# A change to a kernel

A Trainium2 kernel in raw Bass. Each change is traced through the code before it is run; then its result is given, and at the end why.

## The inputs

From the reference program:

~~~python
kernel_name = 'mk_cond_resid_d4_seqx_r4_4c448d'
~~~

The reference program's inputs, by name, type and shape:

~~~text
x: float32 [4, 512, 256]
itok_B_0_8: int32 [4]
itok_B_0_7: int32 [4]
itok_B_0_2: int32 [4]
L0_cond_W1: float32 [10, 256, 64]
L0_cond_b1: float32 [10, 64]
L0_cond_W2: float32 [10, 64, 256]
L0_cond_b2: float32 [10, 256]
L0_cond_gamma: float32 [10, 256]
L0_cond_beta: float32 [10, 256]
L1_cond_weight: float32 [8, 256, 256]
L1_cond_bias: float32 [8, 256]
L2_cond_expert_wi: float32 [4, 256, 1024]
L2_cond_expert_wo: float32 [4, 1024, 256]
L2_cond_share_wi: float32 [3, 256, 1024]
L2_cond_share_wo: float32 [3, 1024, 256]
L2_cond_gate_vecs: float32 [3, 4]
L2_cond_gate_w1: float32 [1024, 256]
L2_cond_gate_w2: float32 [256, 4]
L3_cond_W1: float32 [256, 64]
L3_cond_b1: float32 [64]
L3_cond_v: float32 [64]
~~~

## The kernel

This version passes the check below. Parts that the changes do not touch are left out, as marked.

~~~python
from contextlib import ExitStack
import concourse.bass as bass
from concourse import mybir
ALU = mybir.AluOpType
ACT = mybir.ActivationFunctionType
AX = mybir.AxisListType
F32 = mybir.dt.float32
F32R = mybir.dt.float32r
BF16 = mybir.dt.bfloat16
I32 = mybir.dt.int32
P = 128
NEG = -1e30
LN_EPS = 1e-5
GATE_TEMP = 0.1
class Steps:
    def __init__(self, sem, names, first=0):
        self.sem, self.names, self.first = sem, names.split(), first
    def at(self, i, name):
        return i * len(self.names) + (self.names.index(name) + 1 - self.first * len(self.names))
# ... lines 20 to 25 left out
):
    B, S, D = x.shape
    KD = D // P
    R = S // P
    A = L0_W1.shape[2]
    F = L2_share_wi.shape[2]
    CH = F // P
    NETS = 2 + L2_share_wi.shape[0]
    NG = NETS - 1
# ... lines 35 to 37 left out
    AHEAD = 3
    HALVES = 2 * NETS
    HP = CH // 4
    NT = L2_gate_vecs.shape[0]
# ... lines 42 to 48 stand in the diff
    HB = 3
    LAG = HB - 1
    NET_AT = (2, 0, 1, 3, 4)
    GROUP_AT = (0, 1, 1, 2, 3)
    GROUP_FIRST = (0, CH, 3 * CH, 4 * CH)
    GROUP_END = (CH, 3 * CH, 4 * CH, 5 * CH)
    GATE_OF = (1, 0, 2, 3)
    GROUP_BANKS = ((1, 0), (2, 0), (1, 0), (2, 0))
    LATE_TSUM = SLOTS - CH
# ... lines 58 to 64 stand in the diff
        def psum(name, shape):
            return ctx.enter_context(nc.psum_tensor(name, shape, F32))
        def sem(name):
            return ctx.enter_context(nc.semaphore(name))
        def f32(ap):
            return ap.bitcast(F32)
        ident = sb("ident", [P, P])
# ... lines 72 to 74 left out
        G = 32
# ... lines 76 to 95 left out
        att_w = sb("att_w", [P, KD, A])
        att_w_st = sb("att_w_st", [P, KD, 2 * A], F32R)
        att_b = sb("att_b", [A, 1])
# ... lines 99 to 105 stand in the diff
        ONE_HI, ONE_LO = A, A + G
        w2b = sb("w2b", [ONE_HI + 1, D])
        w2, b2 = w2b[0:A], w2b
        w2_hi = sb("w2_hi", [2 * A, D], F32R)
# ... lines 110 to 112 left out
        beta = sb("beta", [P, KD])
        subj_w = sb("subj_w", [P, KD, D])
        subj_wT_hi = sb("subj_wT_hi", [P, KD, D], F32R)
        subj_wT_lo = sb("subj_wT_lo", [P, KD, D], F32R)
        subj_b = sb("subj_b", [P, KD])
        xbT = sb("xbT", [P, KD, S])
# ... lines 119 to 121 left out
        norm = sb("norm", [P, R, D])
        stats = sb("stats", [P, R, 6])
# ... lines 124 to 126 left out
        mean = sb("mean", [P, R])
        mean_gap = sb("mean_gap", [P, R])
        var_eps = sb("var_eps", [P, R])
        rstd = sb("rstd", [P, R])
        x1T = sb("x1T", [P, KD, S])
        next_x2T = sb("next_x2T", [P, KD, S])
        opT_hi = sb("opT_hi", [P, KD, S], F32R)
        opT_lo = sb("opT_lo", [P, KD, S], F32R)
        x2T_hi = sb("x2T_hi", [P, KD, S], F32R)
        x2T_lo = sb("x2T_lo", [P, KD, S], F32R)
        raw_wi = sb("raw_wi", [P, 2, KD, F // 2])
        raw_wo = sb("raw_wo", [P, 2, CH // 2, D])
# ... lines 139 to 142 left out
        hid_hi = sb("hid_hi", [P, HB, S], F32R)
        hid_lo = sb("hid_lo", [P, HB, S], F32R)
# ... lines 145 to 157 left out
        att_split = sb("att_split", [2 * A, S], F32R)
# ... lines 159 to 190 left out
        den = sb("den", [P, R])
        rden = sb("rden", [P, R])
        den_late = sb("den_late", [P, R])
# ... lines 194 to 206 stand in the diff
            sem("zeros_ready"), sem("const_ready"), sem("const_step"), sem("rel_ready"), sem("att_w_ready"))
        par_step, par_exp_done, mix_ready = sem("par_step"), sem("par_exp_done"), sem("mix_ready")
        x2_hi_ready, x2_lo_ready = sem("x2_hi_ready"), sem("x2_lo_ready")
        w_hi_ready, w_lo_ready, end_wo_lo_ready = sem("w_hi_ready"), sem("w_lo_ready"), sem("end_wo_lo_ready")
        hid_done, hid_hi_ready, hid_lo_ready = sem("hid_done"), sem("hid_hi_ready"), sem("hid_lo_ready")
        net_chunk_done = sem("net_chunk_done")
# ... lines 213 to 225 stand in the diff
        c_pe = Steps(sem("c_pe"), "gate_row rows0 rows1 att score_row tsum out0 out1 out2 out3")
        c_act = Steps(sem("c_act"), "gate_exp x3hi0 x3hi1 rows0 rows1 att_below att edge wgt exp tsum_hi")
        c_dve = Steps(sem("c_dve"), "gate_hi gate_lo gate_scores gate_max gate_rec gates comb00 comb10 comb01 comb11 comb02 comb12 comb03 comb13 x3lo0 x3lo1 mask "
                                    "val_hi val_lo att_sum att_hi att_lo diag score_col prefix max1 suffix tops top below sel own bias max2 edge_hi edge_lo arg "
                                    "wgt_hi phi plo wgt_lo tsum_lo den0 rden0 out0 out1 den1 rden1 out2 out3")
        e_pe = Steps(sem("e_pe"), "gate_h logits att0 att1 score_row0 score_row1 rows0 rows1 score_col tsum out0 out1 out2 out3")
        e_act = Steps(sem("e_act"), "last0 gate_h gate_exp gated0 gated1 att0 att1 rows0 rows1 score_col edge wgt0 wgt_hi0 exp0 tsum exp1 wgt1 wgt_hi1 late2 late3")
        e_dve = Steps(sem("e_dve"), "mask gate_max gate_rec gates comb0 comb1 comb2 comb3 mid last10 last11 ones prefix0 prefix1 suffix1 suffix0 "
                                    "tops top below sel max10 own max20 bias arg0 max11 max21 arg1 late_den0 late_rden0 late_den1 late_rden1 tsum_lo "
                                    "late0 late1 den0 den1 rden0 out0 out1 den2 den3 rden1 out2 out3")
        e_pool = Steps(sem("e_pool"), "comb0 comb1 wgt_lo0 wgt_lo1 late2 late3")
# ... lines 237 to 279 left out
        def adapted_bank(r):
            return (ps_net[:, 0], ps_net[:, 1], ps_hid[:, 0], ps_hid[:, 1])[r][:, 0:D]
        def side_by_side(weights):
            return weights[:, :, 0:A], weights[:, :, A:2 * A]
        def set_bias_row(v, dve, here, done):
            one = slice(ONE_HI, ONE_HI + 1)
            done(v.tensor_copy(w2_lo[one], b2[one]))
            here("b2_hi")
            done(v.tensor_tensor(w2_lo[ONE_LO:ONE_LO + 1], b2[one], f32(w2_lo[one]), ALU.subtract))
        def store_rows(queue, i, tiles, src):
            queue.dma_start(out[bass.ds(i, 1), tiles.start * P:tiles.stop * P].rearrange("o (r p) d -> p (o r) d", p=P),
                         src[:, tiles]).then_inc(out_stored, 16)
# ... lines 292 to 313 stand in the diff
                sp.dma_start(gate_vecs[:], L2_gate_vecs.rearrange("(o t) e -> o (t e)", o=1).to_broadcast([P, NT * NE])).then_inc(small_in, 16)
                with nc.allow_non_contiguous_dma(reason="two vectors, one element to a partition"):
                    sp.dma_start(att_b[:], L3_b1.rearrange("(a o) -> a o", o=1)).then_inc(small_in, 16)
                    for part in (slice(0, A), slice(A, P)):
# ... lines 318 to 323 stand in the diff
                sp.dma_start(gate_w1[:], L2_gate_w1.rearrange("(c p) d -> p c d", p=P)).then_inc(gate_in, 16)
            def load_half(b, h, kind):
                slot, net, part = h % 2, NET_AT[h // 2], h % 2
                if not (isinstance(b, int) and b == 0 and h < 2):
                    sp.wait_ge(w_lo_ready, b * PAIRS + HP * (h - 1))
                cols = slice(part * (F // 2), (part + 1) * (F // 2))
                if net < 2:
                    e = bass.ds(kind + net, 1)
                    wi, wo = L2_expert_wi[e, :, cols], L2_expert_wo[e, cols]
                else:
                    wi, wo = L2_share_wi[net - 2:net - 1, :, cols], L2_share_wo[net - 2:net - 1, cols]
                sp.dma_start(raw_wi[:, slot], wi.rearrange("o (k p) f -> p (o k) f", p=P)).then_inc(raw_in[slot], 16)
                sp.dma_start(raw_wo[:, slot], wo.rearrange("o (c p) d -> p (o c) d", p=P)).then_inc(raw_in[slot], 16)
            def store(i, half):
                sp.wait_ge(c_dve.sem, c_dve.at(i, f"out{2 * half + 1}"))
                store_rows(sp, i, slice(2 * half, 2 * half + 2), out_rows)
            def batch(b, first, last):
                kind = None
# ... lines 342 to 351 stand in the diff
                            sp.wait_ge(gate_rows_in, 16 * done)
                        else:
# ... lines 354 to 369 stand in the diff
            batch(B - 1, False, True)
            sp.wait_ge(e_dve.sem, e_dve.at(0, "late1"))
            store_rows(sp, LATE, slice(0, 2), norm)
            sp.wait_ge(e_dve.sem, e_dve.at(0, "out1"))
            store_rows(sp, B - 1, slice(0, 2), out_rows)
            for t in (2, 3):
                sp.wait_ge(e_dve.sem, e_dve.at(0, f"out{t}"))
                store_rows(sp, B - 1, slice(t, t + 1), out_rows)
            sp.wait_ge(out_stored, 32 * B + 16)
        @block.tensor
        def _(pe):
            mm = nc.tensor.matmul
            def product(dst, pairs, before_lo=None, before_last_hi=None):
# ... lines 383 to 389 left out
                for t, (lh, _, _, rl) in enumerate(pairs):
                    last = mm(dst, lh, rl, start=False, stop=(t == len(pairs) - 1))
                return last
            def product_both(dst, weights, before_lo):
                for k in range(KD):
                    mm(dst, weights[:, k], opT_hi[:, k], start=(k == 0), stop=False)
                pe.wait_ge(*before_lo)
                for k in range(KD):
                    last = mm(dst, weights[:, k], opT_lo[:, k], start=False, stop=(k == KD - 1))
                return last
            def transpose_half(bank, src, h):
                for k in range(KD):
                    for r in range(R // 2):
# ... lines 403 to 414 stand in the diff
                for r in (2 * h, 2 * h + 1):
                    c = slice((r % 2) * D, (r % 2 + 1) * D)
                    rows = slice(r * P, (r + 1) * P)
                    mm(bank[:, c], hT_hi[:, rows], w2_lo[:], start=True, stop=False)
# ... lines 419 to 438 stand in the diff
                    product_both(ps_side[:, 0], w1_st, (a_dve.sem, a_dve.at(i, "xlo1"))).then_inc(a_pe.sem, 1)
                if slot == A_SLOT["adapt"]:
                    for t in range(2):
                        if t == 0:
                            pe.wait_ge(a_pool.sem, a_pool.at(i, "w2_lo"))
                            pe.wait_ge(a_act.sem, a_act.at(i, "hid_up"))
                            pe.wait_ge(a_dve.sem, a_dve.at(i, "hid_lo"))
# ... lines 446 to 457 stand in the diff
                    product(ps_side[:, o], [(subj_wT_hi[:, k, o * P:(o + 1) * P], subj_wT_lo[:, k, o * P:(o + 1) * P],
                                             opT_hi[:, k], opT_lo[:, k]) for k in range(KD)],
                            (a_dve.sem, a_dve.at(i, "x1lo1")), (a_act.sem, a_act.at(i, "x1hi1"))).then_inc(a_pe.sem, 1)
            def prologue():
                warm = ps_hid[:, 2]
                pe.wait_ge(zeros_ready, 1)
                keep_warm(WARM_XT, warm)
                pe.wait_ge(const_ready, 2)
                for h in range(2):
                    pe.wait_ge(x0_in[h], 16)
                    transpose_half(ps_side[:, h], x_rows, h).then_inc(p_pe.sem, 1)
                for h in range(2):
                    adapter_hidden(h)
# ... lines 471 to 477 stand in the diff
                pe.wait_ge(p_dve.sem, p_dve.at(0, "x1T0"))
                x2_part(0, 0)
                normalised_rows(1)
                x2_part(0, 1).then_inc(p_pe.sem, 1)
                pe.wait_ge(p_dve.sem, p_dve.at(0, "x1T1"))
                x2_part(1, 0)
                x2_part(1, 1).then_inc(p_pe.sem, 1)
                for q in range(2):
                    row_product(q, 0)
            def adapter_hidden(h):
                pe.wait_ge(p_act.sem, p_act.at(0, f"xT{h}"))
                if h == 0:
                    pe.wait_ge(w1_in, 16)
                for k in range(KD):
                    last = mm(ps_hid[0:A, h, 0:HS], w1[:, k], x1T[:, k, rows_half(h)], start=(k == 0), stop=(k == KD - 1))
                last.then_inc(p_pe.sem, 1)
            def adapted_rows(r):
                if r % 2 == 0:
                    if r == 2:
                        pe.wait_ge(p_act.sem, p_act.at(0, "hid0"))
                    mm(adapted_bank(r), ident[:], x_rows[:, r], start=True, stop=False)
                    pe.wait_ge(p_act.sem, p_act.at(0, f"hid{r // 2}"))
# ... lines 500 to 503 left out
                mm(adapted_bank(r), hT[:, tile_cols(r)], w2b[:], start=(r % 2 == 1), stop=True).then_inc(p_pe.sem, 1)
            def normalised_rows(h):
                pe.wait_ge(p_act.sem, p_act.at(0, f"xb{h}"))
                pe.wait_ge(p_dve.sem, p_dve.at(0, f"norm{h}"))
                pe.wait_ge(p_act.sem, p_act.at(0, f"norm{h}"))
                transpose_half(ps_side[:, h], norm, h).then_inc(p_pe.sem, 1)
# ... lines 510 to 514 left out
            def row_product(q, h):
                c, dst, rows = slice(q * P, (q + 1) * P), ps_hid[:, ring(0, q), rows_half(h)], rows_half(h)
# ... lines 517 to 531 left out
            def gate_columns():
                for o in range(KD):
                    cols, dst = slice(o * P, (o + 1) * P), ps_side[:, 0, o:o + 1]
# ... lines 535 to 549 left out
            def stage_c(slot, i):
                if slot == C_SLOT["gate"]:
                    pe.wait_ge(a_dve.sem, a_dve.at(i + 1, "x2T0"))
# ... lines 553 to 555 left out
                if 0 <= slot - C_SLOT["rows"] < 2:
                    t = slot - C_SLOT["rows"]
                    if t == 0:
                        pe.wait_ge(c_dve.sem, c_dve.at(i, "comb13"))
                    transpose_rows(t, ps_side[:, t]).then_inc(c_pe.sem, 1)
                if slot == C_SLOT["att"]:
                    pe.wait_ge(att_w_ready, 2)
# ... lines 563 to 573 stand in the diff
                    tile_sums(i)
                if 0 <= slot - C_SLOT["out"] < 2 and i != LATE:
                    t = 2 * (slot - C_SLOT["out"])
                    pooled((t, t + 1), i, "loop")
# ... lines 578 to 642 left out
            def first_product(b, q, first, halved):
# ... lines 644 to 651 left out
                for t, (pair, n, rows, cols) in enumerate(tiles):
                    w, c = pair % RING, slice(n * P, (n + 1) * P)
                    dst = ps_hid[:, ring(b, q), cols]
# ... lines 655 to 672 left out
            def second_product_halved(b, q):
                net, tiles, c = NG - 1, chunks(q, True), q % (CH // 2)
# ... lines 675 to 692 left out
            def second_product(b, q, first, halved):
                if halved and q >= SLOTS - CH:
                    return second_product_halved(b, q)
                net, slot = GROUP_AT[q // CH], ring(b, q)
# ... lines 697 to 699 left out
                for k in range(KD):
                    if opens:
                        bank_free(b, net, k)
                    cols, dst = slice(k * P, (k + 1) * P), ps_net[:, GROUP_BANKS[net][k]]
# ... lines 704 to 706 left out
                for k in range(KD):
                    cols, dst = slice(k * P, (k + 1) * P), ps_net[:, GROUP_BANKS[net][k]]
                    last = mm(dst, wo_hi[:, w, q % 2, cols], hid_lo[:, slot], start=False, stop=closes)
                last.then_inc(net_chunk_done, 1)
            def batch(b, first, last):
                for q in range(SLOTS):
                    first_product(b, q, first, last)
                    if not first and (not last or q < C_SLOT["out"] or q == LATE_TSUM):
                        stage_c(q, b - 1)
                    if not last:
                        stage_a(q, b + 1, not first)
                    if last and q == END_GATE:
# ... lines 719 to 724 stand in the diff
                        last_gates(q + 1)
                if last:
                    second_product(b, SLOTS - 1, first, last)
# ... lines 728 to 733 left out
        @block.scalar
        def _(act):
            fn = nc.scalar.activation
# ... lines 737 to 746 stand in the diff
                if slot == A_SLOT["hid"] + 1:
# ... lines 748 to 755 stand in the diff
                    fn(opT_hi[:, k], x1T[:, k], ACT.Copy).then_inc(a_act.sem, 1)
            def stage_c(slot, i):
                if slot == C_SLOT["logits"]:
                    act.wait_ge(c_dve.sem, c_dve.at(i, "gate_max"))
                    fn(gate_e[:], gate_logits[:], ACT.Exp, bias=neg_gmax[:], accum_out=gate_den[:]).then_inc(c_act.sem, 1)
                if slot == C_SLOT["x3_split"]:
                    for k in range(KD):
                        act.wait_ge(c_dve.sem, c_dve.at(i, f"comb{k}3"))
                        fn(opT_hi[:, k], x3T[:, k], ACT.Copy).then_inc(c_act.sem, 1)
                if 0 <= slot - C_SLOT["rows"] < 2:
                    t = slot - C_SLOT["rows"]
                    act.wait_ge(c_pe.sem, c_pe.at(i, f"rows{t}"))
                    fn(x3_rows[:, 2 * t:2 * t + 2].rearrange("p r d -> p (r d)"), ps_side[:, t], ACT.Copy).then_inc(c_act.sem, 1)
                if slot == C_SLOT["att"]:
                    act.wait_ge(c_pe.sem, c_pe.at(i, "att"))
                    fn(attT[:], ps_side[A:P, 0], ACT.Copy).then_inc(c_act.sem, 1)
# ... lines 772 to 850 left out
            def split_weights(b, p, free):
# ... lines 852 to 857 left out
                raw, net = raw_wo[:, half % 2, 2 * (p % HP):2 * (p % HP) + 2], NET_AT[half // 2]
# ... lines 859 to 873 left out
            def batch(b, first, last):
                for q in range(SLOTS):
# ... lines 876 to 880 left out
                    fn(hid_hi[:, ring(b, q)], ps_hid[:, ring(b, q)], ACT.Relu).then_inc(hid_hi_ready, 1)
# ... lines 882 to 903 left out
            def halves(bank):
                return bank.rearrange("p (k s) -> p k s", k=KD)
            for h in range(2):
                rows = slice(h * R // 2, (h + 1) * R // 2)
                act.dma_start(x_rows[:, rows], x[0:1, rows_half(h)].rearrange("o (r p) d -> p (o r) d", p=P)).then_inc(x0_in[h], 16)
# ... lines 909 to 921 stand in the diff
            def x_beta(h):
                for k in range(KD):
                    last = fn(xbT[:, k, rows_half(h)], halves(ps_side[:, h])[:, k], ACT.Identity, bias=beta[:, k:k + 1])
                last.then_inc(p_act.sem, 1)
            def normalise(h):
                act.wait_ge(p_pool.sem, p_pool.at(0, f"shift{h}"))
                r = 2 * h
                fn(norm[:, r], adapted_bank(r), ACT.Identity, bias=neg_shift[:, r:r + 1], scale=rstd[:, r:r + 1]).then_inc(p_act.sem, 1)
            def first_wi(p):
                fn(wi_hi[:, p], raw_wi[:, 0, :, 2 * p * P:2 * (p + 1) * P], ACT.Copy)
            def first_wo(p):
# ... lines 933 to 947 stand in the diff
            first_wo(1)
            act.wait_ge(subj_b_in, 16)
            for h in range(2):
                act.wait_ge(p_pe.sem, p_pe.at(0, f"y{h}"))
                for o in range(KD):
                    last = fn(x2T_hi[:, o, rows_half(h)], halves(ps_net[:, h])[:, o], ACT.Identity, bias=subj_b[:, o:o + 1])
# ... lines 954 to 963 left out
            store_rows(act, LATE, slice(2, 4), norm)
        @block.vector
        def _(dve):
            v = nc.vector
# ... lines 968 to 986 stand in the diff
                    v.scalar_tensor_tensor(out=hT[0:A], in0=ps_side[0:A, 0], scalar=b1[:], in1=hT[0:A],
                                           op0=ALU.add, op1=ALU.add).then_inc(a_dve.sem, 1)
                    here("hid_sum")
                    v.tensor_scalar(hT_hi[0:A], hT[0:A], 0.0, None, ALU.max).then_inc(a_dve.sem, 1)
                    here("hid_hi")
                    v.scalar_tensor_tensor(out=hT_both[A:P], in0=hT[0:A], scalar=0.0, in1=f32(hT_hi[0:A]),
# ... lines 993 to 1001 stand in the diff
                        v.tensor_tensor(norm[:, rows].rearrange("p r d -> p (r d)"), ps_side[:, t],
                                        x_rows[:, rows].rearrange("p r d -> p (r d)"), ALU.add).then_inc(a_dve.sem, 1)
                if slot == A_SLOT["stats"]:
# ... lines 1005 to 1016 stand in the diff
                        last = v.tensor_scalar(norm[:, r], norm[:, r], mean[:, r:r + 1], rstd[:, r:r + 1], ALU.subtract, ALU.mult)
                    last.then_inc(a_dve.sem, 1)
                if 0 <= slot - A_SLOT["normT"] < KD:
                    k = slot - A_SLOT["normT"]
                    dve.wait_ge(a_pe.sem, a_pe.at(i, f"normT{k}"))
                    here(f"xb{k}")
                    v.scalar_tensor_tensor(out=x1T[:, k], in0=ps_side[:, k], scalar=gamma[:, k:k + 1], in1=xbT[:, k],
                                           op0=ALU.mult, op1=ALU.add).then_inc(a_dve.sem, 1)
                if slot == A_SLOT["x1_lo"]:
                    here("x1T1")
                    for k in range(KD):
                        dve.wait_ge(a_act.sem, a_act.at(i, f"x1hi{k}"))
                        v.tensor_tensor(opT_lo[:, k], x1T[:, k], f32(opT_hi[:, k]), ALU.subtract).then_inc(a_dve.sem, 1)
                if 0 <= slot - A_SLOT["y"] < KD:
                    k = slot - A_SLOT["y"]
                    dve.wait_ge(a_pe.sem, a_pe.at(i, f"y{k}"))
                    if k == 0:
                        dve.wait_ge(subj_b_in, 16 * (i + 1))
                    v.scalar_tensor_tensor(out=next_x2T[:, k], in0=ps_side[:, k], scalar=subj_b[:, k:k + 1], in1=x1T[:, k],
                                           op0=ALU.add, op1=ALU.add).then_inc(a_dve.sem, 1)
# ... lines 1037 to 1080 left out
                def here(name):
                    dve.wait_ge(c_dve.sem, c_dve.at(i, name))
# ... lines 1083 to 1139 left out
                def here(name):
                    dve.wait_ge(c_dve.sem, c_dve.at(i, name))
# ... lines 1142 to 1177 left out
            def attention(slot, i, final):
                (row,), par_c, whole = score_banks(False), par_of(i), slice(0, S)
                def here(name):
                    dve.wait_ge(c_dve.sem, c_dve.at(i, name))
# ... lines 1182 to 1214 left out
                if slot == C_SLOT["tsum"]:
                    part = slice(2 * G, 3 * G)
# ... lines 1217 to 1223 left out
                def here(name):
                    dve.wait_ge(e_dve.sem, e_dve.at(0, name))
# ... lines 1226 to 1373 left out
                def here(name):
                    dve.wait_ge(p_dve.sem, p_dve.at(0, name))
# ... lines 1376 to 1434 left out
            def add_gate_terms(i, net):
                if net == 0:
                    dve.wait_ge(gate_in, 32)
                for k in (0, 1):
                    by = evac_act if k == 1 else evac_dve
                    dve.wait_ge(by.sem, by.at(i, f"g{net}"))
                    weight, row = gate_w1[:, GATE_OF[net] * KD + k], netT[:, net, k, 0:1]
# ... lines 1442 to 1447 left out
            def split_end_wo(p):
                w, half, t = p % RING, p // HP, slice(2 * (p % HP), 2 * (p % HP) + 2)
                dve.wait_ge(w_hi_ready, (B - 1) * PAIRS + p + 1)
                v.tensor_tensor(wo_lo[:, w], raw_wo[:, half % 2, t], f32(wo_hi[:, w]), ALU.subtract).then_inc(end_wo_lo_ready, 1)
            def batch(b, first, last):
                for q in range(SLOTS):
                    dve.wait_ge(hid_hi_ready, b * SLOTS + q + 1)
                    v.scalar_tensor_tensor(out=hid_lo[:, ring(b, q)], in0=ps_hid[:, ring(b, q)], scalar=0.0, in1=f32(hid_hi[:, ring(b, q)]),
                                           op0=ALU.max, op1=ALU.subtract).then_inc(hid_lo_ready, 1)
# ... lines 1457 to 1476 left out
                    add_gate_terms(b, NG - 1)
            v.memset(edge_diag[:], 0.0).then_inc(zeros_ready, 1)
            v.memset(ones[:], 1.0).then_inc(zeros_ready, 1)
# ... lines 1480 to 1485 stand in the diff
            dve.wait_ge(const_step, 1)
            for one in (ONE_HI, ONE_LO):
                v.memset(f32(hT_hi[one:one + 1]), 1.0)
# ... lines 1489 to 1496 left out
            last_rows()
            last_attention()
        @block.gpsimd
# ... lines 1500 to 1508 stand in the diff
                    pool.wait_ge(a_dve.sem, a_dve.at(i, "var_eps"))
                    g.tensor_tensor(rstd[:], var_eps[:], half_pow[:], ALU.pow).then_inc(a_pool.sem, 1)
            def last_rows():
                pool.wait_ge(base_ready, B)
                half = x3T[:, :, rows_half(1)]
                for n in range(NG - 2):
# ... lines 1515 to 1517 left out
                    g.tensor_tensor(half, netT[:, n, :, rows_half(1)], half, ALU.add).then_inc(e_pool.sem, 1)
                part = slice(2 * G, 3 * G)
                for h in range(2):
                    rows = rows_half(h)
                    pool.wait_ge(e_act.sem, e_act.at(0, f"wgt_hi{h}"))
                    g.tensor_tensor(wgt_st[part, rows], wgt[part, 1, rows], f32(wgt_st[part, rows]), ALU.subtract).then_inc(e_pool.sem, 1)
                pool.wait_ge(e_pool.sem, e_pool.at(0, "wgt_lo1"))
                for t in (2, 3):
                    pool.wait_ge(e_act.sem, e_act.at(0, f"late{t}"))
                    g.tensor_tensor(norm[:, t], norm[:, t], x3_rows[:, t], ALU.add).then_inc(e_pool.sem, 1)
            def split_weights(b, p):
# ... lines 1529 to 1532 left out
                if split_by_vector(b, p):
                    g.tensor_tensor(wi_lo[:, w], raw_wi[:, half % 2, :, c], f32(wi_hi[:, w]), ALU.subtract).then_inc(w_lo_ready, 1)
                    return
                g.tensor_tensor(wi_lo[:, w], raw_wi[:, half % 2, :, c], f32(wi_hi[:, w]), ALU.subtract)
                g.tensor_tensor(wo_lo[:, w], raw_wo[:, half % 2, t], f32(wo_hi[:, w]), ALU.subtract).then_inc(w_lo_ready, 1)
            def batch(b, first, last):
                for q in range(SLOTS):
# ... lines 1540 to 1546 left out
                    if q == (END_BASE if last else A_SLOT["base"]):
                        pool.wait_ge(x2_lo_ready, KD * (b + 1))
                        if not first:
                            pool.wait_ge(c_pe.sem, c_pe.at(b - 1, "rows1"))
                        g.tensor_tensor(x3T[:], f32(x2T_hi[:]), f32(x2T_lo[:]), ALU.add).then_inc(base_ready, 1)
            g.memset(ident[:], 0.0).then_inc(const_ready, 1)
# ... lines 1553 to 1556 left out
            g.iota(jcol_i[:], pattern=[[P, R]], base=0, channel_multiplier=1).then_inc(const_ready, 1)
            pool.wait_ge(const_ready, 3)
            for h in range(2):
                rows, r = slice(2 * h, 2 * h + 2), slice(2 * h, 2 * h + 1)
                pool.wait_ge(p_dve.sem, p_dve.at(0, f"var_eps{h}"))
                g.tensor_tensor(rstd[:, rows], var_eps[:, rows], half_pow[:, rows], ALU.pow).then_inc(p_pool.sem, 1)
# ... lines 1563 to 1566 left out
            pool.wait_ge(small_in, 80)
            pool.wait_ge(zeros_ready, 2)
            g.tensor_copy(ones_r[:], ones[:])
            g.tensor_copy(att_v_bc[:], att_v[:].to_broadcast([P, P]))
# ... lines 1571 to 1577 stand in the diff
            pool.wait_ge(const_ready, 4)
            g.tensor_scalar(jcol[:, 0], jcol_i[:], 1.0, None, ALU.add)
            g.tensor_scalar(jcol[:, 1], jcol_i[:], -1.0, float(S), ALU.mult, ALU.add).then_inc(rel_ready, 1)
            batch(0, True, False)
# ... lines 1582 to 1591 left out
def kernel(**inputs):
# ... lines 1593 to 1602 left out
    shape = inputs["x"].shape
# ... lines 1604 to 1607 left out
~~~

## The check

Each version is built for the chip and then run in the instruction-level simulator with its race detector on. The run must end, and the outputs must be finite and agree with the reference within bounds. A version can fail by a data race, a semaphore race, a deadlock, NaN or inf, wrong values, a read of memory that it has not written, or a refusal by the build. The simulator fills memory that was never written with NaN and refuses most reads of bytes that still belong to an earlier tile. The race detector takes semaphore waits and drains, with what follows from them, as order. Queue order serves between TensorE's matmuls and transposes, except in the row-tile case below; on another engine it does not order a compute instruction's write after an earlier compute instruction's read, whatever the distance. It also counts as data races, when nothing orders them, two engines on one PSUM bank and 32-partition quadrant, reads included; two matmuls from different row tiles of one tiling mode into one bank and quadrant; and two Pool instructions in which different Q7 cores both read or both write the same 16 partitions, the cores being counted from each operand's start partition. A wait on an engine's compute instruction covers its earlier compute instructions. Most reads of SBUF or PSUM bytes last written under another tensor's name are refused, padding included.

## Change 1, to the kernel above

~~~diff
--- before.py
+++ after.py
@@ -42,7 +42,7 @@
     NE = L2_gate_vecs.shape[1]
     assert 2 * A == P
     assert PAIRS % RING == 0 and HALVES % 2 == 0 and HP == 2
-    A_SLOT = dict(xT=24, hid=26, subj_w=27, adapt=28, stats=29, xb=31, norm=30, normT=32, x1_hi=33, x1_lo=35, y=36, base=37)
+    A_SLOT = dict(w1=20, blocks=20, xT=22, w2=25, subj_blocks=25, hid=26, subj_w=27, adapt=28, stats=29, xb=31, norm=30, normT=32, x1_hi=33, x1_lo=35, y=36, base=37)
     GATE_SUM = {23: 0, 27: 1, 38: 2}
     C_SLOT = dict(gate_split=0, gate=2, gate_scores=1, logits=2, gates=3, comb=3, x3_split=7, rows=8, mask=9, val=10, att=10, scores=12, prefix=13, suffix=14,
                   max=15, edge=16, exp=17, split=18, tsum=19, out=21)
@@ -58,7 +58,7 @@
     HS = S // 2
     HALF0_END = SLOTS - CH // 2 - 1
     END_BASE, END_GATE = SLOTS // 2 + 2, HALF0_END + 2
-    WARM_XT, WARM_SUBJ = 7, 3
+    WARM_XT, WARM_SUBJ = 6, 3
     with ExitStack() as ctx:
         def sb(name, shape, dt=F32):
             return ctx.enter_context(nc.sbuf_tensor(name, shape, dt))
@@ -99,7 +99,7 @@
         att_v = sb("att_v", [P, 1])
         att_v_bc = sb("att_v_bc", [P, P])
         att_v_hi = sb("att_v_hi", [P, P], F32R)
-        att_v_lo = sb("att_v_lo", [A, P], F32R)
+        att_v_lo = sb("att_v_lo", [P, P], F32R)
         x_rows = sb("x_rows", [P, R, D])
         w1 = sb("w1", [P, KD, A])
         w1_st = sb("w1_st", [P, KD, 2 * A], F32R)
@@ -194,13 +194,16 @@
         rden_late = sb("rden_late", [P, R])
         out_rows = sb("out_rows", [P, R, D])
         first_subj_wT = out_rows[:, 0:KD]
+        BK = 32
+        x_blocks, xT = next_x2T, x1T
+        subj_blocks, subj_wT = subj_w, norm[:, 0:KD]
         ps_hid = psum("ps_hid", [P, HB, S])
         ps_net = psum("ps_net", [P, 3, S])
         ps_side = psum("ps_side", [P, 2, S])
         types_in, small_in, gate_in = sem("types_in"), sem("small_in"), sem("gate_in")
         gate_row_in, gate_rows_in = sem("gate_row_in"), sem("gate_rows_in")
         x0_in = [sem("x0_in0"), sem("x0_in1")]
-        x_in, subj_in, subj_b_in, out_stored = sem("x_in"), sem("subj_in"), sem("subj_b_in"), sem("out_stored")
+        blocks_in, x_in, subj_in, subj_b_in, out_stored = sem("blocks_in"), sem("x_in"), sem("subj_in"), sem("subj_b_in"), sem("out_stored")
         w1_in, b1_in, b2_in, w2_in, beta_in, gamma_in = sem("w1_in"), sem("b1_in"), sem("b2_in"), sem("w2_in"), sem("beta_in"), sem("gamma_in")
         raw_in = [sem("raw_in0"), sem("raw_in1")]
         zeros_ready, const_ready, const_step, rel_ready, att_w_ready = (
@@ -213,13 +216,13 @@
         base_ready = sem("base_ready")
         evac_act = Steps(sem("evac_act"), "g0 g1 g2 g3")
         evac_dve = Steps(sem("evac_dve"), "g0 g1 g2 g3")
-        a_pe = Steps(sem("a_pe"), "xT0 xT1 hid subj_wT adapt0 adapt1 normT0 normT1 y0 y1", 1)
+        a_pe = Steps(sem("a_pe"), "hid adapt0 adapt1 normT0 normT1 y0 y1", 1)
         a_act = Steps(sem("a_act"), "xhi0 xhi1 hid_below hid_up subj_w_hi x1hi0 x1hi1", 1)
-        a_dve = Steps(sem("a_dve"), "w1_hi xlo0 xlo1 w2_hi w2_up b2_hi b2_lo hid_sum hid_hi hid_lo subj_w_lo sum0 sum1 stats sums mean var_eps "
+        a_dve = Steps(sem("a_dve"), "w1_hi xT0 xT1 xlo0 xlo1 w2_hi w2_up b2_hi b2_lo subj_wT hid_sum hid_hi hid_lo subj_w_lo sum0 sum1 stats sums mean var_eps "
                                     "norm xb0 xb1 x1T0 x1T1 x1lo0 x1lo1 x2T0 x2T1", 1)
         a_pool = Steps(sem("a_pool"), "w1_lo w2_lo rstd", 1)
         p_pe = Steps(sem("p_pe"), "xT0 xT1 hid0 adapt0 adapt1 hid1 adapt2 adapt3 subj_wT normT0 normT1 y0 y1")
-        p_act = Steps(sem("p_act"), "xT0 xT1 hid0 xb0 xb1 hid1 norm0 subj_wT norm1")
+        p_act = Steps(sem("p_act"), "xT0 xT1 hid0 xb0 hid1 xb1 norm0 subj_wT norm1")
         p_dve = Steps(sem("p_dve"), "stats0 sum1 stats1 aggr0 var_eps0 norm0 stats2 sum3 stats3 aggr1 var_eps1 x1T0 norm1 x1T1")
         p_pool = Steps(sem("p_pool"), "rstd0 shift0 rstd1 shift1")
         gate_sum = Steps(sem("gate_added"), "g0k0 g0k1 g1k0 g1k1 g2k0 g2k1 g3k0 g3k1")
@@ -292,22 +295,31 @@
         @block.sync
         def _(sp):
             lang_row, subj_row, type_row = (a.rearrange("(o b) -> o b", o=1) for a in (lang_id, subj_id, type_id))
+            def load_blocks(dst, src, sem):
+                for k in range(KD):
+                    for a in range(P // BK):
+                        cols, part = slice(k * P + a * BK, k * P + (a + 1) * BK), slice(a * BK, (a + 1) * BK)
+                        sp.dma_start(dst[part, k].rearrange("p (c e) -> p c e", e=BK),
+                                     src[:, :, cols].rearrange("o (c j) e -> j (o c) e", j=BK)).then_inc(sem, 16)
             def load_x(i):
+                load_blocks(x_blocks, x[bass.ds(i, 1)], blocks_in)
                 sp.dma_start(x_rows[:], x[bass.ds(i, 1)].rearrange("o (r p) d -> p (o r) d", p=P)).then_inc(x_in, 16)
             def load_params(i):
                 lang = sp.value_load(lang_row[0:1, bass.ds(i, 1)], min_val=0, max_val=L0_W1.shape[0] - 1)
                 la = bass.ds(lang, 1)
                 with nc.allow_non_contiguous_dma(reason="a few vectors, one element to a partition"):
+                    sp.dma_start(w1[:], L0_W1[la].rearrange("o (k p) a -> p (o k) a", p=P)).then_inc(w1_in, 16)
                     sp.dma_start(b1[:], L0_b1[la].rearrange("o a -> a o")).then_inc(b1_in, 16)
-                    sp.dma_start(w1[:], L0_W1[la].rearrange("o (k p) a -> p (o k) a", p=P)).then_inc(w1_in, 16)
                     sp.dma_start(b2[ONE_HI:ONE_HI + 1], L0_b2[la]).then_inc(b2_in, 16)
                     sp.dma_start(w2[:], L0_W2[la].rearrange("o a d -> (o a) d")).then_inc(w2_in, 16)
                     sp.dma_start(beta[:], L0_beta[la].rearrange("o (k p) -> p (o k)", p=P)).then_inc(beta_in, 16)
                     sp.dma_start(gamma[:], L0_gamma[la].rearrange("o (k p) -> p (o k)", p=P)).then_inc(gamma_in, 16)
-                    subj = sp.value_load(subj_row[0:1, bass.ds(i, 1)], min_val=0, max_val=L1_weight.shape[0] - 1)
-                    su = bass.ds(subj, 1)
-                    if not (isinstance(i, int) and i == 0):
-                        sp.dma_start(subj_w[:], L1_weight[su].rearrange("o (k p) d -> p (o k) d", p=P)).then_inc(subj_in, 16)
+            def load_subject(i):
+                subj = sp.value_load(subj_row[0:1, bass.ds(i, 1)], min_val=0, max_val=L1_weight.shape[0] - 1)
+                su = bass.ds(subj, 1)
+                if not (isinstance(i, int) and i == 0):
+                    load_blocks(subj_blocks, L1_weight[su], subj_in)
+                with nc.allow_non_contiguous_dma(reason="one element to a partition"):
                     sp.dma_start(subj_b[:], L1_bias[su].rearrange("o (k p) -> p (o k)", p=P)).then_inc(subj_b_in, 16)
             def load_resident():
                 sp.dma_start(type_bc_i[:], type_id.rearrange("(o b) -> o b", o=1).to_broadcast([P, B])).then_inc(types_in, 16)
@@ -318,6 +330,7 @@
                         sp.dma_start(att_v[part], L3_v.rearrange("(a o) -> a o", o=1)).then_inc(small_in, 16)
                 sp.dma_start(att_w[:], L3_W1.rearrange("(k p) a -> p k a", p=P)).then_inc(small_in, 16)
                 sp.dma_start(gate_w2[:], L2_gate_w2.rearrange("(k p) g -> p k g", p=P)).then_inc(gate_in, 16)
+            def load_gate():
                 with nc.allow_non_contiguous_dma(reason="a small matrix, element by element into one row"):
                     for g in range(NG):
                         sp.dma_start(gate_w2_rows[0:1, g], L2_gate_w2[:, g:g + 1].rearrange("(o d) g -> o (d g)", o=1)).then_inc(gate_row_in, 16)
@@ -342,10 +355,16 @@
                 for h in range(HALVES):
                     if h == 2:
                         kind = sp.value_load(type_row[0:1, bass.ds(b, 1)], min_val=0, max_val=NT - 1)
+                    if first and h == 1:
+                        load_resident()
+                        sp.wait_ge(raw_in[0], 32)
                     if not (first and h == 0):
                         load_half(b, h, kind)
                     if first and h == 1:
-                        load_resident()
+                        load_gate()
+                    if h == 3 and not last:
+                        sp.wait_ge(x2_lo_ready, KD * (b + 1))
+                        load_x(b + 1)
                     if first and 2 <= h < 2 + GATE_COPIES:
                         done = h - 2
                         if done:
@@ -354,16 +373,14 @@
                             sp.wait_ge(gate_row_in, 16 * NG)
                         sp.dma_start(gate_w2_rows[1 << done:2 << done], gate_w2_rows[0:1 << done]).then_inc(gate_rows_in, 16)
                     if h == 4 and not last:
-                        if first:
-                            sp.wait_ge(x2_lo_ready, KD)
-                        else:
-                            sp.wait_ge(a_dve.sem, a_dve.at(b, "x2T1"))
-                        load_x(b + 1)
                         load_params(b + 1)
+                    if h == 5 and not last:
+                        load_subject(b + 1)
                     if h == 8 and not first and not last:
                         for half in range(2):
                             store(b - 1, half)
             load_params(0)
+            load_subject(0)
             batch(0, True, False)
             for b in range(1, B - 1):
                 batch(b, False, False)
@@ -403,12 +420,12 @@
                         c = k * HS + r * P
                         last = nc.tensor.transpose(bank[:, c:c + P], src[:, h * R // 2 + r, k * P:(k + 1) * P], ident[:])
                 return last
-            def transpose_subj(bank, with_identity=False):
+            def transpose_subj(bank):
                 for k in range(KD):
                     for o in range(KD):
                         c = k * D + o * P
                         last = nc.tensor.transpose(bank[:, c:c + P], subj_w[:, o, k * P:(k + 1) * P], ident[:])
-                        if with_identity and k == o:
+                        if k == o:
                             last = mm(bank[:, c:c + P], ident[:], ident[:], start=False, stop=True, skip_group_check=True)
                 return last
             def adapt_half(bank, h):
@@ -419,20 +436,9 @@
                     last = mm(bank[:, c], hT_both[:, rows], w2_hi[:], start=False, stop=True)
                 return last
             def stage_a(slot, i, after_c):
-                if 0 <= slot - A_SLOT["xT"] < KD:
-                    k = slot - A_SLOT["xT"]
-                    if k == 0:
-                        pe.wait_ge(x_in, 16 * i)
+                if slot == A_SLOT["hid"]:
                     if after_c:
                         pe.wait_ge(c_dve.sem, c_dve.at(i - 2, "out3"))
-                    for r in range(R):
-                        last = nc.tensor.transpose(ps_side[:, k, r * P:(r + 1) * P], x_rows[:, r, k * P:(k + 1) * P], ident[:])
-                    last.then_inc(a_pe.sem, 1)
-                if slot == A_SLOT["subj_w"]:
-                    pe.wait_ge(subj_in, 16 * (i + 1))
-                    pe.wait_ge(a_dve.sem, a_dve.at(i, "xlo1"))
-                    transpose_subj(ps_side[:, 1]).then_inc(a_pe.sem, 1)
-                if slot == A_SLOT["hid"]:
                     pe.wait_ge(a_act.sem, a_act.at(i, "xhi1"))
                     pe.wait_ge(a_dve.sem, a_dve.at(i, "xlo0"))
                     pe.wait_ge(a_pool.sem, a_pool.at(i, "w1_lo"))
@@ -446,12 +452,6 @@
                         else:
                             pe.wait_ge(a_dve.sem, a_dve.at(i, "subj_w_lo"))
                         adapt_half(ps_side[:, t], t).then_inc(a_pe.sem, 1)
-                if 0 <= slot - A_SLOT["normT"] < KD:
-                    k = slot - A_SLOT["normT"]
-                    pe.wait_ge(a_dve.sem, a_dve.at(i, "norm"))
-                    for r in range(R):
-                        last = nc.tensor.transpose(ps_side[:, k, r * P:(r + 1) * P], norm[:, r, k * P:(k + 1) * P], ident[:])
-                    last.then_inc(a_pe.sem, 1)
                 if 0 <= slot - A_SLOT["y"] < KD:
                     o = slot - A_SLOT["y"]
                     pe.wait_ge(a_act.sem, a_act.at(i, "x1hi0"))
@@ -471,7 +471,7 @@
                     for r in (2 * h, 2 * h + 1):
                         adapted_rows(r)
                 pe.wait_ge(subj_in, 16)
-                transpose_subj(ps_net[:, 2], True).then_inc(p_pe.sem, 1)
+                transpose_subj(ps_net[:, 2]).then_inc(p_pe.sem, 1)
                 normalised_rows(0)
                 keep_warm(WARM_SUBJ, warm)
                 pe.wait_ge(p_act.sem, p_act.at(0, "subj_wT"))
@@ -563,11 +563,18 @@
                     pe.wait_ge(c_act.sem, c_act.at(i, "rows0"))
                     product_both(ps_side[:, 0], att_w_st, (c_dve.sem, c_dve.at(i, "x3lo1"))).then_inc(c_pe.sem, 1)
                 attention(slot, i, False)
+            def normalised(slot, i):
+                if 0 <= slot - A_SLOT["normT"] < KD:
+                    k = slot - A_SLOT["normT"]
+                    pe.wait_ge(a_dve.sem, a_dve.at(i, "norm"))
+                    for r in range(R):
+                        last = nc.tensor.transpose(ps_side[:, k, r * P:(r + 1) * P], norm[:, r, k * P:(k + 1) * P], ident[:])
+                    last.then_inc(a_pe.sem, 1)
             def score_row(slot, i):
                 if slot == C_SLOT["scores"]:
                     row = score_banks(False)[0]
                     pe.wait_ge(c_dve.sem, c_dve.at(i, "att_lo"))
-                    mm(row, att_v_lo[:], att_split[0:A], start=True, stop=False)
+                    mm(row, att_v_lo[:], att_split[:], start=True, stop=False)
                     mm(row, att_v_hi[:], att_split[:], start=False, stop=True).then_inc(c_pe.sem, 1)
             def attention(slot, i, final):
                 if slot == (LATE_TSUM if i == LATE else C_SLOT["tsum"]):
@@ -719,6 +726,8 @@
                         last_gates(q)
                     for s in second_slots(q, last):
                         second_product(b, s, first, last)
+                    if not last:
+                        normalised(q, b + 1)
                     if not first:
                         score_row(q, b - 1)
                     if last and q == END_GATE:
@@ -737,10 +746,10 @@
             def stage_a(slot, i, after_c):
                 if 0 <= slot - A_SLOT["xT"] < KD:
                     k = slot - A_SLOT["xT"]
-                    act.wait_ge(a_pe.sem, a_pe.at(i, f"xT{k}"))
+                    act.wait_ge(a_dve.sem, a_dve.at(i, f"xT{k}"))
                     if after_c:
                         act.wait_ge(c_pe.sem, c_pe.at(i - 2, "att"))
-                    fn(opT_hi[:, k], ps_side[:, k], ACT.Copy).then_inc(a_act.sem, 1)
+                    fn(opT_hi[:, k], xT[:, k], ACT.Copy).then_inc(a_act.sem, 1)
                 if slot == A_SLOT["hid"]:
                     act.wait_ge(a_pe.sem, a_pe.at(i, "hid"))
                     fn(hT[0:A], ps_side[A:P, 0], ACT.Copy).then_inc(a_act.sem, 1)
@@ -748,8 +757,8 @@
                     act.wait_ge(a_dve.sem, a_dve.at(i, "hid_hi"))
                     fn(hT_both[0:A], f32(hT_hi[0:A]), ACT.Copy).then_inc(a_act.sem, 1)
                 if slot == A_SLOT["subj_w"]:
-                    act.wait_ge(a_pe.sem, a_pe.at(i, "subj_wT"))
-                    fn(subj_wT_hi[:].rearrange("p k d -> p (k d)"), ps_side[:, 1], ACT.Copy).then_inc(a_act.sem, 1)
+                    act.wait_ge(a_dve.sem, a_dve.at(i, "subj_wT"))
+                    fn(subj_wT_hi[:], subj_wT, ACT.Copy).then_inc(a_act.sem, 1)
                 if 0 <= slot - A_SLOT["x1_hi"] < KD:
                     k = slot - A_SLOT["x1_hi"]
                     act.wait_ge(a_dve.sem, a_dve.at(i, f"x1T{k}"))
@@ -909,13 +918,9 @@
             act.wait_ge(zeros_ready, 2)
             fn(score_col[:, 0:1], ones[:, 0:1], ACT.Copy)
             subj = act.value_load(subj_id.rearrange("(o b) -> o b", o=1)[0:1, 0:1], min_val=0, max_val=L1_weight.shape[0] - 1)
-            act.dma_start(subj_w[:], L1_weight[bass.ds(subj, 1)].rearrange("o (k p) d -> p (o k) d", p=P)).then_inc(subj_in, 16)
             for h in range(2):
                 act.wait_ge(p_pe.sem, p_pe.at(0, f"xT{h}"))
                 fn(x1T[:, :, rows_half(h)], halves(ps_side[:, h]), ACT.Copy).then_inc(p_act.sem, 1)
-            net, cols = NET_AT[0] - 2, slice(0, F // 2)
-            act.dma_start(raw_wi[:, 0], L2_share_wi[net:net + 1, :, cols].rearrange("o (k p) f -> p (o k) f", p=P)).then_inc(raw_in[0], 16)
-            act.dma_start(raw_wo[:, 0], L2_share_wo[net:net + 1, cols].rearrange("o (c p) d -> p (o c) d", p=P)).then_inc(raw_in[0], 16)
             def adapter_hidden(h):
                 act.wait_ge(p_pe.sem, p_pe.at(0, f"hid{h}"))
                 fn(hT[0:A, rows_half(h)], ps_hid[0:A, h, 0:HS], ACT.Relu, bias=b1[:]).then_inc(p_act.sem, 1)
@@ -933,15 +938,19 @@
                 fn(wo_hi[:, p], raw_wo[:, 0, 2 * p:2 * (p + 1)], ACT.Copy).then_inc(w_hi_ready, 1)
             act.wait_ge(b1_in, 16)
             adapter_hidden(0)
+            act.dma_start(subj_w[:], L1_weight[bass.ds(subj, 1)].rearrange("o (k p) d -> p (o k) d", p=P)).then_inc(subj_in, 16)
+            net, cols = NET_AT[0] - 2, slice(0, F // 2)
+            act.dma_start(raw_wi[:, 0], L2_share_wi[net:net + 1, :, cols].rearrange("o (k p) f -> p (o k) f", p=P)).then_inc(raw_in[0], 16)
+            act.dma_start(raw_wo[:, 0], L2_share_wo[net:net + 1, cols].rearrange("o (c p) d -> p (o c) d", p=P)).then_inc(raw_in[0], 16)
             act.wait_ge(beta_in, 16)
             x_beta(0)
+            adapter_hidden(1)
             x_beta(1)
-            adapter_hidden(1)
             normalise(0)
+            act.wait_ge(p_pe.sem, p_pe.at(0, "subj_wT"))
+            fn(first_subj_wT.rearrange("p k d -> p (k d)"), ps_net[:, 2], ACT.Copy).then_inc(p_act.sem, 1)
             act.wait_ge(raw_in[0], 32)
             first_wi(0)
-            act.wait_ge(p_pe.sem, p_pe.at(0, "subj_wT"))
-            fn(first_subj_wT.rearrange("p k d -> p (k d)"), ps_net[:, 2], ACT.Copy).then_inc(p_act.sem, 1)
             first_wo(0)
             normalise(1)
             first_wi(1)
@@ -968,19 +977,28 @@
             def stage_a(slot, i):
                 def here(name):
                     dve.wait_ge(a_dve.sem, a_dve.at(i, name))
-                if slot == A_SLOT["xT"]:
+                if slot == A_SLOT["w1"]:
                     dve.wait_ge(w1_in, 16 * (i + 1))
                     v.tensor_copy(side_by_side(w1_st)[0], w1[:]).then_inc(a_dve.sem, 1)
+                if 0 <= slot - A_SLOT["blocks"] < KD:
+                    k = slot - A_SLOT["blocks"]
+                    dve.wait_ge(blocks_in, 16 * (P // BK) * KD * i)
+                    v.transpose(xT[:, k], x_blocks[:, k]).then_inc(a_dve.sem, 1)
                 if 0 <= slot - A_SLOT["xT"] < KD:
                     k = slot - A_SLOT["xT"]
                     dve.wait_ge(a_act.sem, a_act.at(i, f"xhi{k}"))
-                    v.tensor_tensor(opT_lo[:, k], ps_side[:, k], f32(opT_hi[:, k]), ALU.subtract).then_inc(a_dve.sem, 1)
-                if slot == A_SLOT["xT"] + 1:
+                    v.tensor_tensor(opT_lo[:, k], xT[:, k], f32(opT_hi[:, k]), ALU.subtract).then_inc(a_dve.sem, 1)
+                if slot == A_SLOT["w2"]:
                     dve.wait_ge(w2_in, 16 * (i + 1))
                     v.tensor_copy(w2_hi[0:A], w2[:]).then_inc(a_dve.sem, 1)
                     v.tensor_copy(w2_hi[A:P], w2[:]).then_inc(a_dve.sem, 1)
                     dve.wait_ge(b2_in, 16 * (i + 1))
                     set_bias_row(v, dve, here, lambda ins: ins.then_inc(a_dve.sem, 1))
+                if slot == A_SLOT["subj_blocks"]:
+                    dve.wait_ge(subj_in, 16 + 16 * (P // BK) * KD * i)
+                    for k in range(KD):
+                        last = v.transpose(subj_wT[:, k], subj_blocks[:, k])
+                    last.then_inc(a_dve.sem, 1)
                 if slot == A_SLOT["hid"]:
                     dve.wait_ge(a_act.sem, a_act.at(i, "hid_below"))
                     dve.wait_ge(b1_in, 16 * (i + 1))
@@ -993,9 +1011,9 @@
                                            op0=ALU.max, op1=ALU.subtract).then_inc(a_dve.sem, 1)
                 if slot == A_SLOT["subj_w"]:
                     dve.wait_ge(a_act.sem, a_act.at(i, "subj_w_hi"))
-                    v.tensor_tensor(subj_wT_lo[:].rearrange("p k d -> p (k d)"), ps_side[:, 1],
-                                    f32(subj_wT_hi[:].rearrange("p k d -> p (k d)")), ALU.subtract).then_inc(a_dve.sem, 1)
+                    v.tensor_tensor(subj_wT_lo[:], subj_wT, f32(subj_wT_hi[:]), ALU.subtract).then_inc(a_dve.sem, 1)
                 if slot == A_SLOT["adapt"]:
+                    dve.wait_ge(x_in, 16 * i)
                     for t in range(2):
                         dve.wait_ge(a_pe.sem, a_pe.at(i, f"adapt{t}"))
                         rows = slice(2 * t, 2 * t + 2)
@@ -1005,12 +1023,10 @@
                     here("sum1")
                     norm_steps(slice(0, R), here, lambda ins: ins.then_inc(a_dve.sem, 1))
                 if slot == A_SLOT["xb"]:
-                    here("xlo1")
                     dve.wait_ge(beta_in, 16 * (i + 1))
                     dve.wait_ge(gamma_in, 16 * (i + 1))
                     for k in range(KD):
-                        v.scalar_tensor_tensor(out=xbT[:, k], in0=f32(opT_hi[:, k]), scalar=beta[:, k:k + 1], in1=f32(opT_lo[:, k]),
-                                               op0=ALU.add, op1=ALU.add).then_inc(a_dve.sem, 1)
+                        v.tensor_scalar(xbT[:, k], xT[:, k], beta[:, k:k + 1], None, ALU.add).then_inc(a_dve.sem, 1)
                 if slot == A_SLOT["norm"]:
                     dve.wait_ge(a_pool.sem, a_pool.at(i, "rstd"))
                     for r in range(R):
@@ -1480,6 +1496,7 @@
             v.memset(hT[A:A + 1], 1.0).then_inc(zeros_ready, 1)
             v.memset(f32(edge_st[:]), 0.0)
             v.memset(prefix_max[:, 0:1], NEG)
+            v.memset(f32(att_v_lo[A:P]), 0.0)
             v.memset(suffix_max[:, S:S + 1], NEG)
             v.memset(f32(hT_hi[A:ONE_LO + 1]), 0.0).then_inc(const_step, 1)
             v.memset(f32(w2_lo[A:ONE_LO + 1]), 0.0)
@@ -1500,9 +1517,10 @@
         def _(pool):
             g = nc.gpsimd
             def stage_a(slot, i):
-                if slot == A_SLOT["xT"]:
+                if slot == A_SLOT["w1"] + 1:
                     pool.wait_ge(a_dve.sem, a_dve.at(i, "w1_hi"))
                     g.tensor_tensor(side_by_side(w1_st)[1], w1[:], f32(side_by_side(w1_st)[0]), ALU.subtract).then_inc(a_pool.sem, 1)
+                if slot == A_SLOT["w2"]:
                     pool.wait_ge(a_dve.sem, a_dve.at(i, "w2_hi"))
                     g.tensor_tensor(w2_lo[0:A], w2[:], f32(w2_hi[0:A]), ALU.subtract).then_inc(a_pool.sem, 1)
                 if slot == A_SLOT["stats"]:
@@ -1571,7 +1589,7 @@
             g.tensor_copy(att_v_hi[:], att_v[:].to_broadcast([P, P]))
             g.tensor_copy(side_by_side(att_w_st)[0], att_w[:]).then_inc(att_w_ready, 1)
             pool.wait_ge(att_w_ready, 1)
-            g.tensor_tensor(att_v_lo[:], att_v_bc[0:A], f32(att_v_hi[0:A]), ALU.subtract)
+            g.tensor_tensor(att_v_lo[0:A], att_v_bc[0:A], f32(att_v_hi[0:A]), ALU.subtract)
             g.tensor_tensor(side_by_side(att_w_st)[1], att_w[:], f32(side_by_side(att_w_st)[0]), ALU.subtract).then_inc(att_w_ready, 1)
             g.iota(tile_i[:], pattern=[[1, R]], base=0, channel_multiplier=-1)
             g.iota(prob[:, 0, 0:P].bitcast(I32), pattern=[[1, P]], base=0, channel_multiplier=-1).then_inc(const_ready, 1)
~~~

### Trace

1. Hunks in order.
- Slots and banks: `A_SLOT` gains w1=20, blocks=20, xT=22, w2=25, subj_blocks=25. `WARM_XT` becomes 6. `att_v_lo` grows to 128 partitions.
- Aliases: `x_blocks, xT = next_x2T, x1T` and `subj_wT = norm[:, 0:KD]`. `blocks_in` is new.
- Step lists: a_pe, a_dve and p_act are renumbered.
- SP: block loads are added, `load_x` moves to h=3, `load_subject` to h=5, and `load_resident`/`load_gate` are split.
- PE: the x and subject transposes leave stage_a, the norm transposes move behind the second products, and the score row uses K=128.
- ACT: reads xT and subj_wT from SBUF; its prologue DMAs move.
- DVE: transposes blocks, reads beta's input from xT, and clears `att_v_lo[A:P]`.
- Pool: w1_lo moves to slot 21, w2_lo to slot 25, and the `att_v_lo` write is now to `att_v_lo[0:A]`.

2. Sizes. Out0..3 give R=4 and S=512. The subject transpose fills one 512-column bank with KD*D, so KD=2 and D=256. HP=2 gives CH=8 and SLOTS=40.

3. Does the blocked load give a true transpose? `load_blocks` puts x[32c+j, 128k+32a+e] at partition 32a+j, column 32c+e. The Vector transpose swaps within each 32×32 block, giving partition 32a+e, column 32c+j, which is feature 128k+32a+e, row 32c+j. For x, c runs to 16 on both sides; for the subject, to 8. The Trainium skill, on VectorE, gives 32×32 blocks only, and the code needs no more than that. The subject result has input feature on the partition and output feature along the row, as y expects.

4. Counts. x uses 4*2=8 DMAs, 128 increments per batch; the wait is `16 * (P // BK) * KD * i`, 128 for i=1. Batch 0 uses `x0_in`, so the totals agree. Subject: 16 from ACT, then 128*i, matching `16 + 16 * ... * i`. Each wait needs every increment issued so far. SP starts the next set only after `x2_lo_ready` of the following batch, later than slots 20 and 25.

5. Step lists.
- DVE runs w1_hi, xT0 at 20, xT1 at 21, xlo0/1 at 22/23, four w2/b2 steps then subj_wT at 25, hid_* at 26, subj_w_lo at 27, sums at 28, norm at 30, xb at 31, x1T at 32/33. The list agrees.
- a_pe: hid 26, adapt 28, normT 32/33, y 36/37. Agrees.
- p_act: hid0, xb0, hid1, xb1, norm0, subj_wT, norm1 match the new code order.
- Pool: w1_lo 21, w2_lo 25, rstd 29. Agrees.

6. Can x_blocks be overwritten while next_x2T is still read? `sp.wait_ge(x2_lo_ready, KD * (b + 1))` stands before `load_x(b + 1)`. It follows the split of batch b, the last use the buffer's name suggests. The y step refills the buffer at slots 36/37, after the transposes read it and ACT handed back xhi. x_rows was read by the sums, earlier than x2T1, and so is covered.

7. xT in x1T. Slot 20 writes it; the prior readers are x1hi, x1lo and the y step of the previous batch, all upstream of x2_lo. Slot 31 reads `xT[:, k]`; its producer is covered through xhi. The write of x1T at 32 has `here(f"xb{k}")` after that read. The removed `here("xlo1")` is not missed, since opT_lo is no longer read there.

8. PE removals. Gone are the waits x_in, subj_in and one xlo1, plus the c_dve out3 wait at xT. The out3 wait reappears before hid, the first write of ps_side in the new stage_a. x_in reappears on DVE before the sums, subj_in before its transposes. adapt1 uses ps_side[:, 1], whose last readers are covered by out3 too.

9. Prologue cycle? SP now waits `raw_in[0]` ≥ 32 before half 1. ACT issues those DMAs after `adapter_hidden(0)`, which needs w1 and b1, already issued by `load_params(0)`, and PE, which needs const_ready 2 from Pool before its `small_in` wait. hid1 precedes adapt2 and the subject transpose; ACT does hid1 before waiting for `p_pe` subj_wT. norm0 depends on adapt1 only. No cycle. small_in still gets its five DMAs from `load_resident`, for 80.

10. Loop cycle? load_half(3) waits for pairs 0..3, h=5 for pairs 0..7; neither needs slot 20's result. At slot 33 PE reaches normT1 after second product 31 at most, whose hid_lo DVE made before waiting.

11. att_v_lo: DVE clears partitions 64..127, Pool writes 0..63. PE waits `att_w_ready` 2 and c_dve att_lo; the latter covers the earlier memset. Zero rows times the low half of att_split add zero. The last batch's own attention code is left out.

12. subj_wT in norm. DVE writes norm[:, 0:2] at slot 25; ACT reads at 27; DVE reads in subj_w_lo at 27; sum0 overwrites rows 0..1 at 28. ACT's read is ordered by the subj_w_hi wait. Is DVE's own read ordered before sum0? sum0 waits x_in and adapt0. PE's adapt0 waits w2_lo, hid_up and hid_lo, none after subj_w_lo; only adapt1 waits subj_w_lo. At slot 28 the ring orders PE only after hid_lo of about slot 25. No printed wait closes this pair, and queue order does not serve.

13. One thing bears on step 12: `GATE_SUM` has 27: 1, so DVE runs `add_gate_terms` in that very slot. Its steps g1k0 and g1k1 carry the `gate_added` semaphore. A DVE wait on g1k0 issued behind stage_a would cover subj_w_lo. The position of the call and the inner waits are left out (lines 1442 to 1447, 1457 to 1476), so the pair stays open.

14. Remaining. Writing norm at slot 25 follows PE's normT reads by most of a batch. The w1_st and w2_hi refills likewise follow the previous hid and adapt products. In SBUF, `att_v_lo` reserves the same bytes per partition as before.

15. Weighing: layout, counts, step orders and the prologue close. The riskiest new access is sum0 over subj_wT. If no self-wait lies between slots 27 and 28, a data race is the forecast. The accumulating gate terms in slot 27 make such a wait somewhat more likely than not, with the printed lines unable to settle it. Every other moved read closes, x1T by `here(f"xb{k}")` and x_blocks by the x2_lo_ready wait, so a narrow pass is expected.

Verdict before the run: it passes the check (chance of passing: 55 in 100).

### Result

The version passed the check. It also gave the right result on a Trainium2 chip.

## Why change 1 passed

A near version failed with a data race:

~~~text
RaceCondition: Serialization hazard (Pool instruction with Q7 core 0 writing SBUF partitions 64-79 then Pool instruction with Q7 core 4 writing SBUF partitions 64-79): the earlier instruction is Pool instruction #24 and engine Pool is only synchronized with Pool instructions through #23 when the current instruction issues; two Q7 cores both reading, or both writing, the same 16 SBUF partitions at the same time can corrupt data and hang the Pool engine (seen on trn2 hardware). Make the Pool engine wait for the earlier instruction's completion before it issues the current one.
Earlier instruction:
[cut]
~~~

From that version to this one:

~~~diff
--- before.py
+++ after.py
@@ -1497,4 +1497,5 @@
             v.memset(f32(edge_st[:]), 0.0)
             v.memset(prefix_max[:, 0:1], NEG)
+            v.memset(f32(att_v_lo[A:P]), 0.0)
             v.memset(suffix_max[:, S:S + 1], NEG)
             v.memset(f32(hT_hi[A:ONE_LO + 1]), 0.0).then_inc(const_step, 1)
@@ -1589,5 +1590,4 @@
             g.tensor_copy(side_by_side(att_w_st)[0], att_w[:]).then_inc(att_w_ready, 1)
             pool.wait_ge(att_w_ready, 1)
-            g.memset(f32(att_v_lo[A:P]), 0.0)
             g.tensor_tensor(att_v_lo[0:A], att_v_bc[0:A], f32(att_v_hi[0:A]), ALU.subtract)
             g.tensor_tensor(side_by_side(att_w_st)[1], att_w[:], f32(side_by_side(att_w_st)[0]), ALU.subtract).then_inc(att_w_ready, 1)
~~~

The easy place to break was the widening of `att_v_lo` to P partitions. `mm(row, att_v_lo[:], att_split[:], start=True, stop=False)` now reads partitions 64 to 127, which something must clear. Here Vector does it: `v.memset(f32(att_v_lo[A:P]), 0.0)`. TensorE waits for `c_dve.at(i, "att_lo")`, a later Vector instruction, and a wait on an engine's compute instruction covers its earlier compute instructions. `att_w_ready` at 2 covers Pool's half.

The near version cleared those rows by `g.memset(f32(att_v_lo[A:P]), 0.0)`. Counted from start partition 64, Q7 core 0 wrote 64-79. A later Pool instruction starting at partition 0 writes 64-79 with core 4. The printed part of the message names no buffer. The earlier instruction is that memset: it is the Pool instruction that the two versions differ by, and it stands right behind a wait. The next printed Pool instruction that writes 64-79 with core 4 is the full-height subtract into `side_by_side(att_w_st)[1]`, with no wait between; the subtract into `att_v_lo[0:A]` uses only cores 0 to 3. Different buffers do not help, because the rule goes by partitions.

The deciding rule comes from the message and the check: two cores writing the same 16 partitions need a completion wait between their Pool instructions. With the memset on Vector, both remaining subtracts start at partition 0 and map each partition to the same core.

The trace in hindsight. The forecast was right. Step 11 decided the uninitialised-row risk: Vector clears 64..127, Pool writes 0..63, and `att_lo` covers the memset. It never asked how Q7 cores map onto partitions when Pool operands start at different partitions, which is what the near version broke. Steps 12 and 13 left the read of `subj_wT` before `sum0` open, resting on left-out lines and a guess about `add_gate_terms`. The pass settles that no race is reported there, but not which line orders the pair. The last batch's own attention code, left out in step 11, ran clean too.

To carry over. When a Pool instruction is added on a partition slice that does not start at 0, compare its core-to-partition map with the neighbouring Pool instructions, whatever buffers they use, and look for a completion wait between them. If the work moves to another engine, find the wait by which the reader covers that engine.
